# A change to a kernel

A Trainium2 kernel in raw Bass. Each change is traced through the code before it is run; then its result is given, and at the end why.

## The inputs

From the reference program:

~~~python
kernel_name = 'mk_seq_postln_d1_jaxref_r4_2717a1'
~~~

The reference program's inputs, by name, type and shape:

~~~text
L0_attn_x: float32 [16, 1024, 256]
L0_attn_Wq: float32 [256, 256]
L0_attn_bq: float32 [256]
L0_attn_Wk: float32 [256, 256]
L0_attn_bk: float32 [256]
L0_attn_Wv: float32 [256, 256]
L0_attn_bv: float32 [256]
L0_attn_Wo: float32 [256, 256]
L0_attn_bo: float32 [256]
L0_ffn_W1: float32 [1024, 256]
L0_ffn_b1: float32 [1024]
L0_ffn_W2: float32 [256, 1024]
L0_ffn_b2: float32 [256]
~~~

## The kernel

This version passes the check below. Parts that the changes do not touch are left out, as marked.

~~~python
import numpy as np
import concourse.bass as bass
from concourse import mybir
from contextlib import ExitStack
B, S, D = 16, 1024, 256
H, HD = 16, 16
F = 1024
P = 128
G = 4
HG = H // G
TQ = S // G
TL = TQ // P
TT = S // P
KC = D // P
FT = F // P
QH = 2
NQ = S // QH
STEPS = QH * TT
VW = HD + 1
PARTS = 3
TERMS = 6
ROWS = TERMS * HD
MROWS = 2
Q_PARTS = [0, 0, 1, 1, 0, 2]
K_PARTS = [0, 1, 0, 1, 2, 0]
EPS = 1e-5
NS1 = HG * TT * 2
MAX_AHEAD = 8
PROJ_PIECES = {1: [{2: "e0 e1", 4: "o0 o1", 15: "v0 v1"}],
               2: [{1: "e0 e1", 3: "o0 o1", 5: "v0 v1"},
                   {9: "e0 e1", 11: "o0 o1", 13: "v0 v1"}]}
T_PIECES = {6: "t1a", 8: "t1b", 10: "t2", 12: "t3a t3b", 18: "t4",
            20: "f0 f1", 22: "f2 f3", 24: "f4 f5", 26: "f6 f7",
            28: "g0 g1", 29: "g2 g3", 30: "g4 g5", 31: "g6 g7"}
MX_SLOT = 16
FIRST_NORM = {(12, 1): "sum 0", (13, 0): "sum 1", (13, 1): "stats 0", (14, 0): "stats 1", (14, 1): "moments 0",
              (16, 1): "norm 0", (17, 0): "norm 1"}
SECOND_NORM = {(0, 0): "sum 0", (0, 1): "sum 1", (1, 0): "stats 0", (1, 1): "stats 1", (2, 0): "moments 0"}
LOW_MAXIMA_AT = (17, 1)
def projected(b, g):
    if isinstance(b, int) and b == 0 and g < 2:
        return [(1, 2 * g), (1, 2 * g + 1)]
    batch, quarter = (b + 1, g + 2) if g < 2 else (b + 2, g - 2)
    return [] if isinstance(batch, int) and batch >= B else [(batch, quarter)]
def pieces(b, g, slot, tail, maxima):
    found = []
    proj = projected(b, g)
    for at, table in zip(proj, PROJ_PIECES.get(len(proj), [])):
        found += [("proj", at, p) for p in table.get(slot, "").split()]
    if tail:
        found += [("tail", (b - 1, g), p) for p in T_PIECES.get(slot, "").split()]
    if maxima and slot == MX_SLOT:
        found.append(("mx", (b + (g + 1) // G, (g + 1) % G), "mx"))
    return found
def maximum_tiles(b, g, n, last):
    per = NS1 // (4 * STEPS)
    before = 4 * (STEPS - MAX_AHEAD)
# ... lines 58 to 64 left out
END_STEPS = """new t1a, old f0, old f1, new t1b, old f2, old f3, new t2, old f4, old f5, new t3a, new t3b, old f6, old f7,
# ... lines 66 to 68 left out
def end_steps():
    for quarter in range(G + 1):
        for step in END_STEPS.split(", "):
            kind, name = step.strip().split(" ", 1)
            at = quarter if kind == "new" else quarter - 1
            if 0 <= at < G:
                yield kind, at, name
def wait_used(engine, semaphore, count):
    if not isinstance(count, int) or count > 0:
        engine.wait_ge(semaphore, count)
def build(nc, x, xt, wqk, bqk, wv, bvc, wo, bo, w1, b1, w2, b2, rope, ident, out):
# ... lines 80 to 82 left out
    ALU = mybir.AluOpType
    ACT = mybir.ActivationFunctionType
    AX = mybir.AxisListType
    qk_d = nc.dram_tensor("qk_parts", (B, 2, D, PARTS, S), bf16).ap()
    v_d = nc.dram_tensor("v_ones", (B, G, P, TT * HG * VW), fp32).ap()
    at_d = nc.dram_tensor("attention", (B, G, P, S), fp32).ap()
    m_d = nc.dram_tensor("maxima", (B, G, MROWS, HG * S), bf16).ap()
    with ExitStack() as ctx:
        def sb(name, shape, dt=fp32):
            return ctx.enter_context(nc.sbuf_tensor(name, shape, dt))
        def pb(name, shape):
            return ctx.enter_context(nc.psum_tensor(name, shape, fp32))
        def sem(name):
            return ctx.enter_context(nc.semaphore(name))
        id_sb = sb("id_sb", [P, P])
        ones = sb("ones", [P, P])
        wqk_sb = sb("wqk_sb", [P, KC, 2, 2, P])
        bqk_sb = sb("bqk_sb", [P, 2, 2])
        wv_sb = sb("wv_sb", [P, KC, D])
        wo_sb = sb("wo_sb", [P, KC, D])
        w1_sb = sb("w1_sb", [P, KC, F], fp32r)
        w2_sb = sb("w2_sb", [P, FT, D], fp32r)
        b1_sb = sb("b1_sb", [P, FT])
        bvc_sb = sb("bvc_sb", [P, KC])
# ... lines 107 to 110 left out
        asum = sb("asum", [P, 2])
        thr = sb("thr", [P, 2, 2])
        xt_sb = sb("xt_sb", [P, KC, TQ])
        ev_sb = sb("ev_sb", [P, 2, TQ])
        od_sb = sb("od_sb", [P, 2, TQ])
        ec = sb("ec", [P, 2, TQ])
        os_ = sb("os_", [P, 2, TQ])
        es = sb("es", [P, 2, TQ])
        oc = sb("oc", [P, 2, TQ])
        rot = sb("rot", [P, 2, 2, TQ])
        rest = sb("rest", [P, 2, 2, TQ])
        parts = sb("parts", [P, 2, 2, PARTS, TQ], bf16)
        v_st = sb("v_st", [P, G, TL, HG, VW])
        qa = [sb(f"qa{i}", [P, HG, S], bf16) for i in range(G)]
        ka = [sb(f"ka{i}", [P, HG, S], bf16) for i in range(G)]
# ... lines 126 to 131 left out
        at_sb = sb("at_sb", [P, G, TQ])
        rden = sb("rden", [P, TL, H])
        att = sb("att", [P, TL, D])
# ... lines 135 to 147 left out
        y2 = sb("y2", [P, TL, D])
        st2 = sb("st2", [P, TL, 6])
        mv2 = sb("mv2", [P, TL, 2])
        ve2 = sb("ve2", [P, TL])
        rstd2 = sb("rstd2", [P, TL])
        res = sb("res", [P, TL, D])
        sc = [pb(f"sc{i}", [P, 2, NQ]) for i in range(2)]
        ms = [pb(f"ms{i}", [P, 512]) for i in range(2)]
        ob = pb("ob", [P, NQ])
        job = pb("job", [P, 512])
        names = """weights_loaded rope_loaded bias_spread bias_ready bias_folded consts_loaded w1_loaded w2_loaded abs_summed sums_ready thresholds_set thr_half signs_done ternary_done
            ones_set rows_set powers_set xt_loaded even_ready even_taken odd_ready odd_taken v_ready v_taken roped products
            rotated rest_done mid_done parts_done parts_stored v_stored
            m_stored m_loaded s1_ready s1_taken max_done mx_ready high_done mx_taken
# ... lines 162 to 169 left out
        def upto(b, g, each, n):
            return b * (G * each) + (g * each + n)
        block = ctx.enter_context(nc.Block())
        QK_DMAS = 2 * TERMS
        def bank_of(name, end):
            if end and name[0] == "f":
                pair = int(name[1]) // 2 % 2
                return f"sc{pair}", sc[pair][:, 0, :]
            if end and name[0] == "g":
                return "ms0", ms[0][:, :]
            return "job", job[:, :]
        def rotate(wait, engine, b, g):
            tt = engine.tensor_tensor
            cos = cs_sb[:, 0, :, g * TQ:(g + 1) * TQ]
            sin = cs_sb[:, 1, :, g * TQ:(g + 1) * TQ]
            wait_used(wait, s["roped"], upto(b, g, 2, 0))
            wait.wait_ge(s["even_taken"], upto(b, g, 1, 1))
            tt(ec[:, :, :], ev_sb[:, :, :], cos, ALU.mult).then_inc(s["products"], 1)
            tt(es[:, :, :], ev_sb[:, :, :], sin, ALU.mult).then_inc(s["products"], 1)
            wait.wait_ge(s["odd_taken"], upto(b, g, 1, 1))
            tt(os_[:, :, :], od_sb[:, :, :], sin, ALU.mult).then_inc(s["products"], 1)
            tt(oc[:, :, :], od_sb[:, :, :], cos, ALU.mult).then_inc(s["products"], 1)
            wait.wait_ge(s["products"], upto(b, g, 4, 4))
            wait_used(wait, s["parts_stored"], upto(b, g, 32, 0))
            wait_used(wait, s["parts_done"], upto(b, g, 1, 0))
            tt(rot[:, :, 0, :], ec[:, :, :], os_[:, :, :], ALU.subtract)
            tt(rot[:, :, 1, :], es[:, :, :], oc[:, :, :], ALU.add)
            tt(parts[:, :, 0, 0, :], ec[:, :, :], os_[:, :, :], ALU.subtract).then_inc(s["roped"], 1)
            tt(parts[:, :, 1, 0, :], es[:, :, :], oc[:, :, :], ALU.add).then_inc(s["roped"], 1)
        def split(wait, engine, b, g):
            tt = engine.tensor_tensor
            wait.wait_ge(s["roped"], upto(b, g, 2, 2))
            tt(rest[:, :, :, :], rot[:, :, :, :], parts[:, :, :, 0, :], ALU.subtract).then_inc(s["rest_done"], 1)
            tt(parts[:, :, :, 1, :], rot[:, :, :, :], parts[:, :, :, 0, :], ALU.subtract).then_inc(s["mid_done"], 1)
            wait.wait_ge(s["rest_done"], upto(b, g, 1, 1))
            wait.wait_ge(s["mid_done"], upto(b, g, 1, 1))
            tt(parts[:, :, :, 2, :], rest[:, :, :, :], parts[:, :, :, 1, :], ALU.subtract).then_inc(s["parts_done"], 1)
        @block.sync
        def _(sp):
            def proj_in(b, g):
                wait_used(sp, s["v_ready"], upto(b, g, 1, 0))
                sp.dma_start(xt_sb[:, :, :], xt[b].rearrange("(c p) t -> p c t", p=P)[:, :, g * TQ:(g + 1) * TQ]
                             ).then_inc(s["xt_loaded"], 16)
            def proj_out(b, g):
                sp.wait_ge(s["v_taken"], upto(b, g, 1, 1))
                sp.dma_start(v_d[b].rearrange("g p n -> p g n")[:, :, g * TL * HG * VW:(g + 1) * TL * HG * VW],
                             v_st[:, :, :, :, :].rearrange("p g t h c -> p g (t h c)")).then_inc(s["v_stored"], 16)
                sp.wait_ge(s["parts_done"], upto(b, g, 1, 1))
                for i in range(2):
                    sp.dma_start(
                        qk_d[b, i].rearrange("(p e) a t -> p (e a) t", e=2)[:, :, g * TQ:(g + 1) * TQ],
                        parts[:, i].rearrange("p e a t -> p (e a) t")).then_inc(s["parts_stored"], 16)
            def load_qk(b, g):
                if g == 0:
                    sp.wait_ge(s["v_stored"], upto(b, G, 16, 0))
                    sp.wait_ge(s["parts_stored"], upto(b, G, 32, 0))
                for i, dst, order in ((1, ka[g], K_PARTS), (0, qa[g], Q_PARTS)):
                    rows = qk_d[b, i, g * HG * HD:(g + 1) * HG * HD].rearrange("(h r) a t -> a r h t", r=HD)
                    for n, a in enumerate(order):
                        sp.dma_start(dst[n * HD:(n + 1) * HD, :, :], rows[a]).then_inc(qk_loaded[g], 16)
            def load_v(b, g):
                sp.dma_start(v_sb[g % 2][:, :, :, :].rearrange("p t h c -> p (t h c)"), v_d[b, g]
                             ).then_inc(v_loaded[g % 2], 16)
            def move_maxima(b, g):
                sp.wait_ge(s["mx_taken"], upto(b, g, 1, 1))
                sp.dma_start(m_d[b, g].rearrange("m (r c) -> r m c", c=P), nm[:, :, :]).then_inc(s["m_stored"], 16)
                sp.wait_ge(s["m_stored"], upto(b, g, 16, 16))
                sp.dma_start(qa[g][ROWS:ROWS + MROWS, :, :].rearrange("p h t -> p (h t)"), m_d[b, g]
                             ).then_inc(s["m_loaded"], 16)
            def store_attention(b, g, qh):
                sp.wait_ge(s["o_taken"], upto(b, g, QH, qh + 1))
                sp.dma_start(at_d[b, g, :, qh * NQ:(qh + 1) * NQ], at_st[qh][:, :]).then_inc(at_stored[qh], 16)
# ... lines 242 to 252 left out
                             ).then_inc(s["at_loaded"], 16)
            def tail_out(b, g):
                sp.wait_ge(s["res_done"], upto(b, g, 1, 1))
                sp.dma_start(out[b, g * TQ:(g + 1) * TQ].rearrange("(t p) f -> p t f", p=P), res[:, :, :]
                             ).then_inc(s["out_stored"], 16)
            def unit(b, g, tail, last, first, tail_before):
                proj = projected(b, g)
                if proj:
                    proj_in(*proj[0])
                if not (first and g == 0):
                    store_attention(b + (g - 1) // G, (g - 1) % G, 1)
                if tail:
                    tail_in(b - 1, g)
                if not (last and g >= 2):
                    load_qk(b + (g + 2) // G, (g + 2) % G)
                if not (last and g == G - 1):
                    load_v(b + (g + 1) // G, (g + 1) % G)
                if tail if g else tail_before:
                    tail_out(b - 1 + (g - 1) // G, (g - 1) % G)
                if len(proj) > 1:
                    proj_in(*proj[1])
                if proj:
                    proj_out(*proj[0])
                if not (last and g == G - 1):
                    move_maxima(b + (g + 1) // G, (g + 1) % G)
                store_attention(b, g, 0)
                if len(proj) > 1:
                    proj_out(*proj[1])
            def batch(b, tail=True, last=False, first=False, tail_before=True):
                for g in range(G):
                    unit(b, g, tail, last, first, tail_before)
            proj_in(0, 0)
            sp.dma_start(wqk_sb[:, :, :, :, :], wqk).then_inc(s["weights_loaded"], 16)
            sp.dma_start(bqk_sb[:, :, :], bqk).then_inc(s["weights_loaded"], 16)
            sp.dma_start(wv_sb[:, :, :], wv.rearrange("(c p) f -> p c f", p=P)).then_inc(s["weights_loaded"], 16)
            sp.dma_start(cs_sb[:, :, :, :], rope).then_inc(s["rope_loaded"], 16)
            sp.dma_start(prob[0][:, :, :].rearrange("p h q -> p (h q)").rearrange("p (c f) -> p c f", c=KC),
                         w1.rearrange("(c p) f -> p c f", p=P)).then_inc(s["w1_loaded"], 16)
            sp.dma_start(prob[1][:, :, :].rearrange("p h q -> p (h q)").rearrange("p (c f) -> p c f", c=FT),
                         w2.rearrange("(c p) f -> p c f", p=P)).then_inc(s["w2_loaded"], 16)
            sp.dma_start(id_sb[:, :], ident).then_inc(s["consts_loaded"], 16)
            sp.dma_start(wo_sb[:, :, :], wo.rearrange("(c p) f -> p c f", p=P)).then_inc(s["consts_loaded"], 16)
            sp.dma_start(bo_sb[:, :], bo.partition_broadcast(P)).then_inc(s["consts_loaded"], 16)
            sp.dma_start(b2_sb[:, :], b2.partition_broadcast(P)).then_inc(s["consts_loaded"], 16)
            sp.dma_start(b1_sb[:, :], b1).then_inc(s["consts_loaded"], 16)
            sp.dma_start(bvc_sb[:, :], bvc).then_inc(s["consts_loaded"], 16)
            for g in range(G):
                if g < G - 1:
                    proj_in(0, g + 1)
                proj_out(0, g)
            sp.wait_ge(s["abs_summed"], 2)
            load_qk(0, 0)
            load_qk(0, 1)
# ... lines 306 to 315 left out
            for g in range(G + 1):
                if g < G:
                    tail_in(B - 1, g)
                if g > 0:
                    tail_out(B - 1, g - 1)
            sp.wait_ge(s["out_stored"], 16 * B * G)
        @block.tensor
        def _(pe):
            def proj_piece(b, g, name, bank_free):
                kind, i = name[0], int(name[1])
                if name == "e0":
                    pe.wait_ge(s["xt_loaded"], upto(b, g, 16, 16))
                if i == 0:
                    for what, n in bank_free:
                        wait_used(pe, s[what], n)
                for c in range(KC):
                    if kind == "v":
                        last = nc.tensor.matmul(job[:, i * D:(i + 1) * D], xt_sb[:, c, i * P:(i + 1) * P],
                                                wv_sb[:, c, :], start=(c == 0), stop=(c == KC - 1))
                    else:
                        last = nc.tensor.matmul(job[:, i * TQ:(i + 1) * TQ], wqk_sb[:, c, i, "eo".index(kind), :],
                                                xt_sb[:, c, :], start=(c == 0), stop=(c == KC - 1))
                full = {"e": "even", "o": "odd", "v": "v"}[kind]
                if i == 1:
                    last.then_inc(s[full + "_ready"], 1)
                return [(full + "_taken", upto(b, g, 1, 1))]
# ... lines 342 to 401 left out
            def maximum(b, g, tiles):
                for n in tiles:
                    j, qt, kh = n // (2 * TT), n // 2 % TT, n % 2
                    if n == 0:
                        pe.wait_ge(qk_loaded[g], b * (16 * QK_DMAS) + 16 * QK_DMAS)
                    if not (isinstance(b, int) and upto(b, g, NS1, n) < 2):
                        pe.wait_ge(s["s1_taken"], upto(b, g, NS1, n - 1))
                    nc.tensor.matmul(ms[n % 2][:, :], qa[g][0:ROWS, j, qt * P:(qt + 1) * P],
                                     ka[g][0:ROWS, j, kh * 512:(kh + 1) * 512], start=True, stop=True
                                     ).then_inc(s["s1_ready"], 1)
            def transpose_maxima(b, g, name, bank_free):
                for what, n in bank_free:
                    wait_used(pe, s[what], n)
                pe.wait_ge(s["max_done"], upto(b, g, 1, 1))
                nc.tensor.transpose(job[0:HG * TT, 0:P], mx[:, :], id_sb[:, :]).then_inc(s["mx_ready"], 1)
                return [("mx_taken", upto(b, g, 1, 1))]
# ... lines 418 to 428 left out
            def weigh(b, g, st_):
                qh, tt = st_ // TT, st_ % TT
                if st_ == 0:
                    pe.wait_ge(v_loaded[g % 2], b * 32 + (g // 2 + 1) * 16)
                    if isinstance(b, int) and b == 0 and g == 0:
                        pe.wait_ge(s["ob_zero"], 1)
                pe.wait_ge(s["exp_done"], upto(b, g, 2 * STEPS, 2 * st_ + 2))
                if tt == 0:
                    wait_used(pe, s["o_taken"], upto(b, g, QH, qh))
                for j in range(HG):
                    last = nc.tensor.matmul(ob[32 * j:32 * j + VW, :], v_sb[g % 2][:, tt, j, :], prob[st_ % 2][:, j, :],
                                            start=(tt == 0), stop=(tt == TT - 1))
                last.then_inc(s["pv_done"], 1)
            def run(jobs, free):
                for stage, at, name in jobs:
                    piece = {"mx": transpose_maxima, "proj": proj_piece, "tail": tail_piece}[stage]
                    free = piece(*at, name, free)
                return free
            def batch(b, tail=True, last=False, first=False):
                free = [("mx_taken", upto(b, 0, 1, 1))] + ([("t6_taken", upto(b, 0, TL, -G * TL))] if tail else [])
                for g in range(G):
                    nxt = not (last and g == G - 1)
                    for st_ in range(STEPS):
                        jobs = [pieces(b, g, 2 * st_ + half, tail, nxt) for half in range(2)]
                        tiles = [maximum_tiles(b, g, 4 * st_ + n, last) for n in range(4)]
                        scores(b, g, st_, 0, first)
                        maximum(*tiles[0])
                        if jobs[0]:
                            free = run(jobs[0], free)
                            maximum(*tiles[1])
                            scores(b, g, st_, 1, first)
                        else:
                            scores(b, g, st_, 1, first)
                            maximum(*tiles[1])
                        free = run(jobs[1], free)
                        maximum(*tiles[2])
                        if st_ > 0:
                            weigh(b, g, st_ - 1)
                        elif not (first and g == 0):
                            weigh(b + (g - 1) // G, (g - 1) % G, STEPS - 1)
                        maximum(*tiles[3])
            pe.wait_ge(s["ones_set"], 1)
            pe.wait_ge(s["weights_loaded"], 48)
            free = []
            for g in range(G):
                for name in ("e0", "e1", "o0", "o1", "v0", "v1"):
# ... lines 475 to 477 left out
            nc.tensor.matmul(job[:, 0:2], ones[:, :], asum[:, :], start=True, stop=True).then_inc(s["sums_ready"], 1)
            maximum(0, 0, range(NS1))
            pe.wait_ge(s["consts_loaded"], 96)
            pe.wait_ge(s["bias_spread"], KC)
            pe.wait_ge(s["thr_half"], 1)
            for c in range(KC):
                last = nc.tensor.matmul(job[:, 0:D], res[:, c, 0:P], wo_sb[:, c, :], start=(c == 0), stop=(c == KC - 1))
            last.then_inc(s["bias_ready"], 1)
            transpose_maxima(0, 0, "mx", [("bias_folded", 1)])
            pe.wait_ge(s["ternary_done"], 2)
            pe.wait_ge(s["rows_set"], G)
            batch(0, tail=False, first=True)
            batch(1)
# ... lines 491 to 503 left out
        def _(act):
            def exps(b, g, st_, pair):
                act.wait_ge(s["s2_ready"], upto(b, g, 2 * STEPS, 2 * st_ + pair + 1))
                if pair == 0 and not (isinstance(b, int) and b == 0 and g == 0 and st_ < 2):
                    act.wait_ge(s["pv_done"], upto(b, g, STEPS, st_ - 1))
                nc.scalar.activation(prob[st_ % 2][:, 2 * pair:2 * pair + 2, :], sc[pair][:, :, :], ACT.Exp
                                     ).then_inc(s["exp_done"], 1)
            def take_outputs(b, g, qh):
                act.wait_ge(s["pv_done"], upto(b, g, STEPS, (qh + 1) * TT))
                wait_used(act, at_stored[qh], upto(b, g, 16, 0))
                nc.scalar.activation(at_st[qh][:, :], ob[:, :], ACT.Copy).then_inc(s["o_taken"], 1)
            def proj_piece(b, g, name):
                if name == "v1":
                    act.wait_ge(s["v_ready"], upto(b, g, 1, 1))
                    wait_used(act, s["v_stored"], upto(b, g, 16, 0))
                    for tl in range(TL):
                        done = nc.scalar.activation(
                            v_st[:, :, tl, :, 0:HD],
                            job[:, tl * D:(tl + 1) * D].rearrange("p (g h c) -> p g h c", g=G, h=HG), ACT.Copy)
                    done.then_inc(s["v_taken"], 1)
                if name not in ("e1", "o1"):
                    return
                eo = "eo".index(name[0])
                full = ("even", "odd")[eo]
                act.wait_ge(s[full + "_ready"], upto(b, g, 1, 1))
                wait_used(act, s["products"], upto(b, g, 4, 0))
                for i in range(2):
                    done = nc.scalar.activation((ev_sb, od_sb)[eo][:, i, :], job[:, i * TQ:(i + 1) * TQ], ACT.Identity,
                                                bias=bqk_sb[:, i, eo:eo + 1])
                done.then_inc(s[full + "_taken"], 1)
# ... lines 534 to 551 left out
            def batch(b, tail=True, first=False):
                for g in range(G):
                    for st_ in range(STEPS):
                        for half in range(2):
                            exps(b, g, st_, half)
                            if st_ == TT + 1 and half == 0:
                                take_outputs(b, g, 0)
                            if st_ == 1 and half == 0 and not (first and g == 0):
                                take_outputs(b + (g - 1) // G, (g - 1) % G, 1)
                            for stage, at, name in pieces(b, g, 2 * st_ + half, tail, False):
                                {"proj": proj_piece, "tail": tail_piece}[stage](*at, name)
            act.wait_ge(s["weights_loaded"], 48)
            act.wait_ge(s["ones_set"], 1)
            for g in range(G):
                for name in ("e1", "o1", "v1"):
                    proj_piece(0, g, name)
                if g < 2:
                    act.wait_ge(s[("w1_loaded", "w2_loaded")[g]], 16)
                    nc.scalar.activation(qa[g][:, 0:2, :].rearrange("p h q -> p (h q)"),
                                         prob[g][:, :, :].rearrange("p h q -> p (h q)"),
                                         ACT.Abs, accum_out=asum[:, g:g + 1]).then_inc(s["abs_summed"], 1)
            act.wait_ge(s["consts_loaded"], 96)
            act.wait_ge(s["ternary_done"], 2)
            batch(0, tail=False, first=True)
# ... lines 576 to 584 left out
        def _(dve):
            def maximum(b, g, tiles):
                for n in tiles:
                    if n == 0:
                        wait_used(dve, s["max_done"], upto(b, g, 1, 0))
                    dve.wait_ge(s["s1_ready"], upto(b, g, NS1, n + 1))
                    nc.vector.reduce_max(mxp[:, n % 2, n // 2:n // 2 + 1], ms[n % 2][:, :], AX.X
                                         ).then_inc(s["s1_taken"], 1)
            def combine(b, g):
                dve.wait_ge(s["s1_taken"], upto(b, g, NS1, NS1))
                wait_used(dve, s["mx_ready"], upto(b, g, 1, 0))
                nc.vector.tensor_tensor(mx[:, :], mxp[:, 0, :], mxp[:, 1, :], ALU.max).then_inc(s["max_done"], 1)
            def take_maxima(b, g):
                dve.wait_ge(s["mx_ready"], upto(b, g, 1, 1))
                wait_used(dve, s["m_stored"], upto(b, g, 16, 0))
                nc.vector.tensor_scalar(nm[:, 0, :], job[0:HG * TT, 0:P], -1.0, None, ALU.mult
                                        ).then_inc(s["high_done"], 1)
            def take_low_maxima(b, g):
                dve.wait_ge(s["high_done"], upto(b, g, 1, 1))
                nc.vector.scalar_tensor_tensor(out=nm[:, 1, :], in0=job[0:HG * TT, 0:P], scalar=-1.0, in1=nm[:, 0, :],
                                               op0=ALU.mult, op1=ALU.subtract).then_inc(s["mx_taken"], 1)
            def statistics(b, g, tl, src_done, src, stats, tag):
                dve.wait_ge(s[src_done], upto(b, g, TL, tl + 1))
                if tl:
                    dve.wait_ge(s["stats" + tag], upto(b, g, TL, tl))
                nc.vector.bn_stats(stats[:, tl, :], src[:, tl, :]).then_inc(s["stats" + tag], 1)
# ... lines 611 to 632 left out
            def add_residual(b, g, tl, product, other_done, other, dst, bank):
                dve.wait_ge(s[product + "_ready"], upto(b, g, 1, 1))
                dve.wait_ge(s[other_done], upto(b, g, 1, 1))
                nc.vector.tensor_tensor(dst[:, tl, :], bank[:, tl * D:(tl + 1) * D], other[:, tl, :], ALU.add
                                        ).then_inc(s[product + "_taken"], 1)
# ... lines 638 to 652 left out
            def second_norm(b, g, step, end=False):
                if step is None:
                    return
                kind, tl = step.split()[0], int(step.split()[-1])
                if kind == "sum":
                    wait_used(dve, s["res_done"], upto(b, g, 1, 0))
                    add_residual(b, g, tl, "t6", "h1b_done", h1b, y2, bank_of("g7", end)[1])
                elif kind == "stats":
                    statistics(b, g, tl, "t6_taken", y2, st2, "2_done")
                else:
                    moments_of(b, g, st2, mv2, ve2, "2_done")
            def batch(b, tail=True, last=False, tail_before=True):
                for g in range(G):
                    nxt = not (last and g == G - 1)
                    before = b - 1 + (g - 1) // G, (g - 1) % G
                    for slot in range(2 * STEPS):
                        for part in range(2):
                            maximum(*maximum_tiles(b, g, 2 * slot + part, last))
                            if part and nxt and slot == 2 * (STEPS - MAX_AHEAD) - 1:
                                combine(b + (g + 1) // G, (g + 1) % G)
                            if tail if g else tail_before:
                                second_norm(*before, SECOND_NORM.get((slot, part)))
                            if tail:
                                first_norm(b - 1, g, FIRST_NORM.get((slot, part)))
                            if nxt and (slot, part) == LOW_MAXIMA_AT:
                                take_low_maxima(b + (g + 1) // G, (g + 1) % G)
                        for stage, at, name in pieces(b, g, slot, tail, nxt):
                            if stage == "mx":
                                take_maxima(*at)
                            elif stage == "tail":
                                tail_piece(*at, name)
            nc.vector.memset(ob[:, :], 0.0).then_inc(s["ob_zero"], 1)
            nc.vector.memset(v_st[:, :, :, :, :].rearrange("p g t h c -> p (g t h c)"), 1.0)
            nc.vector.memset(ones[:, :], 1.0).then_inc(s["ones_set"], 1)
            for i in range(G):
                nc.vector.memset(ka[i][ROWS:ROWS + MROWS, :, :], 1.0).then_inc(s["rows_set"], 1)
            dve.wait_ge(s["ones_set"], 1)
            dve.wait_ge(s["weights_loaded"], 48)
            dve.wait_ge(s["rope_loaded"], 16)
            for g in range(G):
                rotate(dve, nc.vector, 0, g)
                split(dve, nc.vector, 0, g)
            dve.wait_ge(s["sums_ready"], 1)
            nc.vector.tensor_scalar(thr[:, 1, :], job[:, 0:2], 1.0 / (D * F), EPS, ALU.mult, ALU.add
                                    ).then_inc(s["thr_half"], 1)
            dve.wait_ge(s["thr_half"], 1)
            nc.vector.tensor_scalar(thr[:, 0, :], thr[:, 1, :], 0.5, None, ALU.mult).then_inc(s["thr_half"], 1)
            dve.wait_ge(s["thr_half"], 2)
            nc.vector.tensor_scalar(thr[:, 1, :], thr[:, 0, :], -1.0, None, ALU.mult).then_inc(s["thresholds_set"], 1)
            dve.wait_ge(s["thresholds_set"], 1)
            for i, w in enumerate((w1_sb, w2_sb)):
# ... lines 704 to 707 left out
                nc.vector.tensor_scalar(below, raw, thr[:, 1, i:i + 1], None, ALU.is_lt).then_inc(s["signs_done"], 1)
                dve.wait_ge(s["signs_done"], i + 1)
                nc.vector.scalar_tensor_tensor(out=w[:, :, :].rearrange("p c f -> p (c f)"), in0=raw, scalar=thr[:, 0, i:i + 1], in1=below,
                                               op0=ALU.is_gt, op1=ALU.subtract).then_inc(s["ternary_done"], 1)
            maximum(0, 0, range(NS1))
            combine(0, 0)
            dve.wait_ge(s["consts_loaded"], 96)
            for c in range(KC):
                nc.vector.tensor_scalar(res[:, c, 0:P], ones[:, :], bvc_sb[:, c:c + 1], None, ALU.mult
                                        ).then_inc(s["bias_spread"], 1)
            dve.wait_ge(s["bias_ready"], 1)
            nc.vector.tensor_tensor(bo_sb[:, :], job[:, 0:D], bo_sb[:, :], ALU.add).then_inc(s["bias_folded"], 1)
            take_maxima(0, 0)
            take_low_maxima(0, 0)
# ... lines 722 to 737 left out
        def _(pool):
            def add_bias(b, g, src_done, n, src, bias, dst, used, done):
                pool.wait_ge(s[src_done], n)
                wait_used(pool, s[used], upto(b, g, TL, 0))
                for tl in range(TL):
                    last = nc.gpsimd.tensor_tensor(dst[:, tl, :], src[:, tl, :], bias[:, :], ALU.add)
                last.then_inc(s[done], 1)
            def sum_x(b, g):
                add_bias(b, g, "xn_loaded", upto(b, g, 16, 16), xn, bo_sb, xb, "t3_taken", "xb_done")
            def sum_h1(b, g):
                add_bias(b, g, "h1_done", upto(b, g, TL, TL), h1, b2_sb, h1b, "t6_taken", "h1b_done")
            def power(b, g, var, dst, tag):
                pool.wait_ge(s["var" + tag], upto(b, g, TL, TL))
                nc.gpsimd.tensor_tensor(dst[:, :], var[:, :], half_sb[:, :], ALU.pow).then_inc(s["rstd" + tag], 1)
            def low_parts(b, g, tiles):
                for f in tiles:
                    pool.wait_ge(s["f_taken"], upto(b, g, FT, f + 1))
                    pool.wait_ge(s["hid_high"], upto(b, g, FT, f + 1))
                    nc.gpsimd.tensor_tensor(hid_r[1][:, f, :], hid[f % 2][:, :], hid_r[0][:, f, :], ALU.subtract
                                            ).then_inc(s["hid_low"], 1)
            def finish_second_norm(b, g):
                power(b, g, ve2, rstd2, "2_done")
                pool.wait_ge(s["rstd2_done"], upto(b, g, 1, 1))
                wait_used(pool, s["out_stored"], upto(b, g, 16, 0))
                each = [P, TL, D]
                nc.gpsimd.tensor_tensor(res[:, :, :], y2[:, :, :], mv2[:, :, 0:1].broadcast_to(each), ALU.subtract
                                        ).then_inc(s["centred"], 1)
                pool.wait_ge(s["centred"], upto(b, g, 1, 1))
                nc.gpsimd.tensor_tensor(res[:, :, :], res[:, :, :], rstd2[:, :].unsqueeze(2).broadcast_to(each), ALU.mult
                                        ).then_inc(s["res_done"], 1)
            def unit(b, g, tail, tail_before):
                proj = projected(b, g)
                if tail if g else tail_before:
                    finish_second_norm(b - 1 + (g - 1) // G, (g - 1) % G)
                if tail:
                    sum_x(b - 1, g)
                for at in proj:
                    rotate(pool, nc.gpsimd, *at)
                    split(pool, nc.gpsimd, *at)
                if tail:
                    power(b - 1, g, ve, rstd, "_done")
                    sum_h1(b - 1, g)
                    low_parts(b - 1, g, range(FT))
            def batch(b, tail=True, tail_before=True):
                for g in range(G):
                    unit(b, g, tail, tail_before)
            nc.gpsimd.memset(half_sb[:, :], -0.5).then_inc(s["powers_set"], 1)
            pool.wait_ge(s["consts_loaded"], 96)
            pool.wait_ge(s["rope_loaded"], 16)
            pool.wait_ge(s["powers_set"], 1)
            pool.wait_ge(s["bias_folded"], 1)
            batch(0, tail=False, tail_before=False)
            batch(1, tail_before=False)
# ... lines 791 to 805 left out
def rope_table():
    one = np.float32(1.0)
# ... lines 808 to 812 left out
    return np.ascontiguousarray(np.tile(table, (H, 1, 1, 1)).astype(np.float32))
def kernel(**inputs):
# ... lines 815 to 817 left out
    def pairs(w):
        return np.moveaxis(w.reshape(H, HD // 2, 2, *w.shape[1:]), 2, 0).reshape(2, P, *w.shape[1:])
    wqk = np.stack([pairs(a["L0_attn_Wq"]), pairs(a["L0_attn_Wk"])])
    wqk = wqk.reshape(2, 2, P, KC, P).transpose(4, 3, 0, 1, 2)
# ... lines 822 to 840 left out
    args = [nc.dram_tensor(n, v.shape, mybir.dt.from_np(v.dtype), kind="ExternalInput").ap() for n, v in arrays.items()]
    args.append(nc.dram_tensor("out", (B, S, D), mybir.dt.float32, kind="ExternalOutput").ap())
# ... lines 843 to 846 left out
~~~

## The check

Each version is built for the chip and then run in the instruction-level simulator with its race detector on. The run must end, and the outputs must be finite and agree with the reference within bounds. A version can fail by a data race, a semaphore race, a deadlock, NaN or inf, wrong values, a read of memory that it has not written, or a refusal by the build. The simulator fills memory that was never written with NaN and refuses most reads of bytes that still belong to an earlier tile. The race detector takes semaphore waits and drains, with what follows from them, as order. Queue order serves between TensorE's matmuls and transposes, except in the row-tile case below; on another engine it does not order a compute instruction's write after an earlier compute instruction's read, whatever the distance. It also counts as data races, when nothing orders them, two engines on one PSUM bank and 32-partition quadrant, reads included; two matmuls from different row tiles of one tiling mode into one bank and quadrant; and two Pool instructions in which different Q7 cores both read or both write the same 16 partitions, the cores being counted from each operand's start partition. A wait on an engine's compute instruction covers its earlier compute instructions. Most reads of SBUF or PSUM bytes last written under another tensor's name are refused, padding included.

## Change 1, to the kernel above

~~~diff
--- before.py
+++ after.py
@@ -32,6 +32,8 @@
 T_PIECES = {6: "t1a", 8: "t1b", 10: "t2", 12: "t3a t3b", 18: "t4",
             20: "f0 f1", 22: "f2 f3", 24: "f4 f5", 26: "f6 f7",
             28: "g0 g1", 29: "g2 g3", 30: "g4 g5", 31: "g6 g7"}
+SPLIT_SLOT = 28
+SECOND_SPLIT_SLOT = 6
 MX_SLOT = 16
 FIRST_NORM = {(12, 1): "sum 0", (13, 0): "sum 1", (13, 1): "stats 0", (14, 0): "stats 1", (14, 1): "moments 0",
               (16, 1): "norm 0", (17, 0): "norm 1"}
@@ -42,6 +44,8 @@
         return [(1, 2 * g), (1, 2 * g + 1)]
     batch, quarter = (b + 1, g + 2) if g < 2 else (b + 2, g - 2)
     return [] if isinstance(batch, int) and batch >= B else [(batch, quarter)]
+def projected_next(b, g):
+    return projected(b + (g + 1) // G, (g + 1) % G)[:1]
 def pieces(b, g, slot, tail, maxima):
     found = []
     proj = projected(b, g)
@@ -96,9 +100,9 @@
             return ctx.enter_context(nc.semaphore(name))
         id_sb = sb("id_sb", [P, P])
         ones = sb("ones", [P, P])
-        wqk_sb = sb("wqk_sb", [P, KC, 2, 2, P])
+        wqk_r = [sb(f"wqk_r{i}", [P, KC, 2, 2, P], fp32r) for i in range(2)]
         bqk_sb = sb("bqk_sb", [P, 2, 2])
-        wv_sb = sb("wv_sb", [P, KC, D])
+        wv_r = [sb(f"wv_r{i}", [P, KC, D], fp32r) for i in range(2)]
         wo_sb = sb("wo_sb", [P, KC, D])
         w1_sb = sb("w1_sb", [P, KC, F], fp32r)
         w2_sb = sb("w2_sb", [P, FT, D], fp32r)
@@ -111,14 +115,12 @@
         asum = sb("asum", [P, 2])
         thr = sb("thr", [P, 2, 2])
         xt_sb = sb("xt_sb", [P, KC, TQ])
+        xt_r = [sb(f"xt_r{i}", [P, KC, TQ], fp32r) for i in range(2)]
         ev_sb = sb("ev_sb", [P, 2, TQ])
         od_sb = sb("od_sb", [P, 2, TQ])
-        ec = sb("ec", [P, 2, TQ])
         os_ = sb("os_", [P, 2, TQ])
-        es = sb("es", [P, 2, TQ])
         oc = sb("oc", [P, 2, TQ])
         rot = sb("rot", [P, 2, 2, TQ])
-        rest = sb("rest", [P, 2, 2, TQ])
         parts = sb("parts", [P, 2, 2, PARTS, TQ], bf16)
         v_st = sb("v_st", [P, G, TL, HG, VW])
         qa = [sb(f"qa{i}", [P, HG, S], bf16) for i in range(G)]
@@ -150,12 +152,13 @@
         mv2 = sb("mv2", [P, TL, 2])
         ve2 = sb("ve2", [P, TL])
         rstd2 = sb("rstd2", [P, TL])
-        res = sb("res", [P, TL, D])
+        wqk_raw = at_sb[:, :, :].rearrange("p g t -> p (g t)")
+        wv_raw = att[:, :, :].rearrange("p t f -> p (t f)")
         sc = [pb(f"sc{i}", [P, 2, NQ]) for i in range(2)]
         ms = [pb(f"ms{i}", [P, 512]) for i in range(2)]
         ob = pb("ob", [P, NQ])
         job = pb("job", [P, 512])
-        names = """weights_loaded rope_loaded bias_spread bias_ready bias_folded consts_loaded w1_loaded w2_loaded abs_summed sums_ready thresholds_set thr_half signs_done ternary_done
+        names = """weights_loaded weights_high weights_low xt_high xt_low rope_loaded bias_spread bias_ready bias_folded consts_loaded w1_loaded w2_loaded abs_summed sums_ready thresholds_set thr_half signs_done ternary_done
             ones_set rows_set powers_set xt_loaded even_ready even_taken odd_ready odd_taken v_ready v_taken roped products
             rotated rest_done mid_done parts_done parts_stored v_stored
             m_stored m_loaded s1_ready s1_taken max_done mx_ready high_done mx_taken
@@ -183,31 +186,31 @@
             cos = cs_sb[:, 0, :, g * TQ:(g + 1) * TQ]
             sin = cs_sb[:, 1, :, g * TQ:(g + 1) * TQ]
             wait_used(wait, s["roped"], upto(b, g, 2, 0))
+            wait_used(wait, s["parts_done"], upto(b, g, 1, 0))
             wait.wait_ge(s["even_taken"], upto(b, g, 1, 1))
-            tt(ec[:, :, :], ev_sb[:, :, :], cos, ALU.mult).then_inc(s["products"], 1)
-            tt(es[:, :, :], ev_sb[:, :, :], sin, ALU.mult).then_inc(s["products"], 1)
+            tt(rot[:, :, 0, :], ev_sb[:, :, :], cos, ALU.mult).then_inc(s["products"], 1)
+            tt(rot[:, :, 1, :], ev_sb[:, :, :], sin, ALU.mult).then_inc(s["products"], 1)
             wait.wait_ge(s["odd_taken"], upto(b, g, 1, 1))
             tt(os_[:, :, :], od_sb[:, :, :], sin, ALU.mult).then_inc(s["products"], 1)
             tt(oc[:, :, :], od_sb[:, :, :], cos, ALU.mult).then_inc(s["products"], 1)
             wait.wait_ge(s["products"], upto(b, g, 4, 4))
             wait_used(wait, s["parts_stored"], upto(b, g, 32, 0))
-            wait_used(wait, s["parts_done"], upto(b, g, 1, 0))
-            tt(rot[:, :, 0, :], ec[:, :, :], os_[:, :, :], ALU.subtract)
-            tt(rot[:, :, 1, :], es[:, :, :], oc[:, :, :], ALU.add)
-            tt(parts[:, :, 0, 0, :], ec[:, :, :], os_[:, :, :], ALU.subtract).then_inc(s["roped"], 1)
-            tt(parts[:, :, 1, 0, :], es[:, :, :], oc[:, :, :], ALU.add).then_inc(s["roped"], 1)
+            tt(parts[:, :, 0, 0, :], rot[:, :, 0, :], os_[:, :, :], ALU.subtract)
+            tt(parts[:, :, 1, 0, :], rot[:, :, 1, :], oc[:, :, :], ALU.add)
+            tt(rot[:, :, 0, :], rot[:, :, 0, :], os_[:, :, :], ALU.subtract).then_inc(s["roped"], 1)
+            tt(rot[:, :, 1, :], rot[:, :, 1, :], oc[:, :, :], ALU.add).then_inc(s["roped"], 1)
         def split(wait, engine, b, g):
             tt = engine.tensor_tensor
             wait.wait_ge(s["roped"], upto(b, g, 2, 2))
-            tt(rest[:, :, :, :], rot[:, :, :, :], parts[:, :, :, 0, :], ALU.subtract).then_inc(s["rest_done"], 1)
             tt(parts[:, :, :, 1, :], rot[:, :, :, :], parts[:, :, :, 0, :], ALU.subtract).then_inc(s["mid_done"], 1)
+            tt(rot[:, :, :, :], rot[:, :, :, :], parts[:, :, :, 0, :], ALU.subtract).then_inc(s["rest_done"], 1)
             wait.wait_ge(s["rest_done"], upto(b, g, 1, 1))
             wait.wait_ge(s["mid_done"], upto(b, g, 1, 1))
-            tt(parts[:, :, :, 2, :], rest[:, :, :, :], parts[:, :, :, 1, :], ALU.subtract).then_inc(s["parts_done"], 1)
+            tt(parts[:, :, :, 2, :], rot[:, :, :, :], parts[:, :, :, 1, :], ALU.subtract).then_inc(s["parts_done"], 1)
         @block.sync
         def _(sp):
             def proj_in(b, g):
-                wait_used(sp, s["v_ready"], upto(b, g, 1, 0))
+                wait_used(sp, s["xt_low"], upto(b, g, 1, 0))
                 sp.dma_start(xt_sb[:, :, :], xt[b].rearrange("(c p) t -> p c t", p=P)[:, :, g * TQ:(g + 1) * TQ]
                              ).then_inc(s["xt_loaded"], 16)
             def proj_out(b, g):
@@ -253,12 +256,12 @@
                              ).then_inc(s["at_loaded"], 16)
             def tail_out(b, g):
                 sp.wait_ge(s["res_done"], upto(b, g, 1, 1))
-                sp.dma_start(out[b, g * TQ:(g + 1) * TQ].rearrange("(t p) f -> p t f", p=P), res[:, :, :]
+                sp.dma_start(out[b, g * TQ:(g + 1) * TQ].rearrange("(t p) f -> p t f", p=P), y2[:, :, :]
                              ).then_inc(s["out_stored"], 16)
             def unit(b, g, tail, last, first, tail_before):
                 proj = projected(b, g)
-                if proj:
-                    proj_in(*proj[0])
+                if len(proj) > 1:
+                    proj_in(*proj[1])
                 if not (first and g == 0):
                     store_attention(b + (g - 1) // G, (g - 1) % G, 1)
                 if tail:
@@ -269,10 +272,10 @@
                     load_v(b + (g + 1) // G, (g + 1) % G)
                 if tail if g else tail_before:
                     tail_out(b - 1 + (g - 1) // G, (g - 1) % G)
-                if len(proj) > 1:
-                    proj_in(*proj[1])
                 if proj:
                     proj_out(*proj[0])
+                for at in projected_next(b, g):
+                    proj_in(*at)
                 if not (last and g == G - 1):
                     move_maxima(b + (g + 1) // G, (g + 1) % G)
                 store_attention(b, g, 0)
@@ -282,9 +285,9 @@
                 for g in range(G):
                     unit(b, g, tail, last, first, tail_before)
             proj_in(0, 0)
-            sp.dma_start(wqk_sb[:, :, :, :, :], wqk).then_inc(s["weights_loaded"], 16)
+            sp.dma_start(wqk_raw.rearrange("p (c i e m) -> p c i e m", c=KC, i=2, e=2), wqk).then_inc(s["weights_loaded"], 16)
             sp.dma_start(bqk_sb[:, :, :], bqk).then_inc(s["weights_loaded"], 16)
-            sp.dma_start(wv_sb[:, :, :], wv.rearrange("(c p) f -> p c f", p=P)).then_inc(s["weights_loaded"], 16)
+            sp.dma_start(wv_raw.rearrange("p (c f) -> p c f", c=KC), wv.rearrange("(c p) f -> p c f", p=P)).then_inc(s["weights_loaded"], 16)
             sp.dma_start(cs_sb[:, :, :, :], rope).then_inc(s["rope_loaded"], 16)
             sp.dma_start(prob[0][:, :, :].rearrange("p h q -> p (h q)").rearrange("p (c f) -> p c f", c=KC),
                          w1.rearrange("(c p) f -> p c f", p=P)).then_inc(s["w1_loaded"], 16)
@@ -297,8 +300,7 @@
             sp.dma_start(b1_sb[:, :], b1).then_inc(s["consts_loaded"], 16)
             sp.dma_start(bvc_sb[:, :], bvc).then_inc(s["consts_loaded"], 16)
             for g in range(G):
-                if g < G - 1:
-                    proj_in(0, g + 1)
+                proj_in((g + 1) // G, (g + 1) % G)
                 proj_out(0, g)
             sp.wait_ge(s["abs_summed"], 2)
             load_qk(0, 0)
@@ -324,17 +326,19 @@
             def proj_piece(b, g, name, bank_free):
                 kind, i = name[0], int(name[1])
                 if name == "e0":
-                    pe.wait_ge(s["xt_loaded"], upto(b, g, 16, 16))
+                    pe.wait_ge(s["xt_low"], upto(b, g, 1, 1))
                 if i == 0:
                     for what, n in bank_free:
                         wait_used(pe, s[what], n)
-                for c in range(KC):
+                terms = [(c, wp, xp) for c in range(KC) for wp, xp in ((0, 0), (1, 0), (0, 1))]
+                for n, (c, wp, xp) in enumerate(terms):
+                    ends = {"start": n == 0, "stop": n == len(terms) - 1}
                     if kind == "v":
-                        last = nc.tensor.matmul(job[:, i * D:(i + 1) * D], xt_sb[:, c, i * P:(i + 1) * P],
-                                                wv_sb[:, c, :], start=(c == 0), stop=(c == KC - 1))
+                        last = nc.tensor.matmul(job[:, i * D:(i + 1) * D], xt_r[xp][:, c, i * P:(i + 1) * P],
+                                                wv_r[wp][:, c, :], **ends)
                     else:
-                        last = nc.tensor.matmul(job[:, i * TQ:(i + 1) * TQ], wqk_sb[:, c, i, "eo".index(kind), :],
-                                                xt_sb[:, c, :], start=(c == 0), stop=(c == KC - 1))
+                        last = nc.tensor.matmul(job[:, i * TQ:(i + 1) * TQ], wqk_r[wp][:, c, i, "eo".index(kind), :],
+                                                xt_r[xp][:, c, :], **ends)
                 full = {"e": "even", "o": "odd", "v": "v"}[kind]
                 if i == 1:
                     last.then_inc(s[full + "_ready"], 1)
@@ -468,7 +472,7 @@
                             weigh(b + (g - 1) // G, (g - 1) % G, STEPS - 1)
                         maximum(*tiles[3])
             pe.wait_ge(s["ones_set"], 1)
-            pe.wait_ge(s["weights_loaded"], 48)
+            pe.wait_ge(s["weights_low"], 2)
             free = []
             for g in range(G):
                 for name in ("e0", "e1", "o0", "o1", "v0", "v1"):
@@ -481,7 +485,7 @@
             pe.wait_ge(s["bias_spread"], KC)
             pe.wait_ge(s["thr_half"], 1)
             for c in range(KC):
-                last = nc.tensor.matmul(job[:, 0:D], res[:, c, 0:P], wo_sb[:, c, :], start=(c == 0), stop=(c == KC - 1))
+                last = nc.tensor.matmul(job[:, 0:D], y2[:, c, 0:P], wo_sb[:, c, :], start=(c == 0), stop=(c == KC - 1))
             last.then_inc(s["bias_ready"], 1)
             transpose_maxima(0, 0, "mx", [("bias_folded", 1)])
             pe.wait_ge(s["ternary_done"], 2)
@@ -512,6 +516,10 @@
                 act.wait_ge(s["pv_done"], upto(b, g, STEPS, (qh + 1) * TT))
                 wait_used(act, at_stored[qh], upto(b, g, 16, 0))
                 nc.scalar.activation(at_st[qh][:, :], ob[:, :], ACT.Copy).then_inc(s["o_taken"], 1)
+            def split_x(b, g):
+                act.wait_ge(s["xt_loaded"], upto(b, g, 16, 16))
+                wait_used(act, s["v_ready"], upto(b, g, 1, 0))
+                nc.scalar.activation(xt_r[0][:, :, :], xt_sb[:, :, :], ACT.Copy).then_inc(s["xt_high"], 1)
             def proj_piece(b, g, name):
                 if name == "v1":
                     act.wait_ge(s["v_ready"], upto(b, g, 1, 1))
@@ -560,11 +568,23 @@
                                 take_outputs(b + (g - 1) // G, (g - 1) % G, 1)
                             for stage, at, name in pieces(b, g, 2 * st_ + half, tail, False):
                                 {"proj": proj_piece, "tail": tail_piece}[stage](*at, name)
+                            if 2 * st_ + half == SECOND_SPLIT_SLOT:
+                                for at in projected(b, g)[1:]:
+                                    split_x(*at)
+                            if 2 * st_ + half == SPLIT_SLOT:
+                                for at in projected_next(b, g):
+                                    split_x(*at)
             act.wait_ge(s["weights_loaded"], 48)
+            for w, raw in ((wqk_r, wqk_raw), (wv_r, wv_raw)):
+                high = w[0][:, :, :, :, :].rearrange("p c i e m -> p (c i e m)") if w is wqk_r else (
+                    w[0][:, :, :].rearrange("p c f -> p (c f)"))
+                nc.scalar.activation(high, raw, ACT.Copy).then_inc(s["weights_high"], 1)
+            split_x(0, 0)
             act.wait_ge(s["ones_set"], 1)
             for g in range(G):
                 for name in ("e1", "o1", "v1"):
                     proj_piece(0, g, name)
+                split_x((g + 1) // G, (g + 1) % G)
                 if g < 2:
                     act.wait_ge(s[("w1_loaded", "w2_loaded")[g]], 16)
                     nc.scalar.activation(qa[g][:, 0:2, :].rearrange("p h q -> p (h q)"),
@@ -655,7 +675,7 @@
                     return
                 kind, tl = step.split()[0], int(step.split()[-1])
                 if kind == "sum":
-                    wait_used(dve, s["res_done"], upto(b, g, 1, 0))
+                    wait_used(dve, s["out_stored"], upto(b, g, 16, 0))
                     add_residual(b, g, tl, "t6", "h1b_done", h1b, y2, bank_of("g7", end)[1])
                 elif kind == "stats":
                     statistics(b, g, tl, "t6_taken", y2, st2, "2_done")
@@ -684,10 +704,12 @@
             nc.vector.memset(ob[:, :], 0.0).then_inc(s["ob_zero"], 1)
             nc.vector.memset(v_st[:, :, :, :, :].rearrange("p g t h c -> p (g t h c)"), 1.0)
             nc.vector.memset(ones[:, :], 1.0).then_inc(s["ones_set"], 1)
-            for i in range(G):
-                nc.vector.memset(ka[i][ROWS:ROWS + MROWS, :, :], 1.0).then_inc(s["rows_set"], 1)
+            for n, (w, raw) in enumerate(((wqk_r, wqk_raw), (wv_r, wv_raw))):
+                high, low = (part[:, :, :, :, :].rearrange("p c i e m -> p (c i e m)") if n == 0 else
+                             part[:, :, :].rearrange("p c f -> p (c f)") for part in w)
+                dve.wait_ge(s["weights_high"], n + 1)
+                nc.vector.tensor_tensor(low, raw, high, ALU.subtract).then_inc(s["weights_low"], 1)
             dve.wait_ge(s["ones_set"], 1)
-            dve.wait_ge(s["weights_loaded"], 48)
             dve.wait_ge(s["rope_loaded"], 16)
             for g in range(G):
                 rotate(dve, nc.vector, 0, g)
@@ -713,7 +735,7 @@
             combine(0, 0)
             dve.wait_ge(s["consts_loaded"], 96)
             for c in range(KC):
-                nc.vector.tensor_scalar(res[:, c, 0:P], ones[:, :], bvc_sb[:, c:c + 1], None, ALU.mult
+                nc.vector.tensor_scalar(y2[:, c, 0:P], ones[:, :], bvc_sb[:, c:c + 1], None, ALU.mult
                                         ).then_inc(s["bias_spread"], 1)
             dve.wait_ge(s["bias_ready"], 1)
             nc.vector.tensor_tensor(bo_sb[:, :], job[:, 0:D], bo_sb[:, :], ALU.add).then_inc(s["bias_folded"], 1)
@@ -742,6 +764,10 @@
                 for tl in range(TL):
                     last = nc.gpsimd.tensor_tensor(dst[:, tl, :], src[:, tl, :], bias[:, :], ALU.add)
                 last.then_inc(s[done], 1)
+            def split_x(b, g):
+                pool.wait_ge(s["xt_high"], upto(b, g, 1, 1))
+                nc.gpsimd.tensor_tensor(xt_r[1][:, :, :], xt_sb[:, :, :], xt_r[0][:, :, :], ALU.subtract
+                                        ).then_inc(s["xt_low"], 1)
             def sum_x(b, g):
                 add_bias(b, g, "xn_loaded", upto(b, g, 16, 16), xn, bo_sb, xb, "t3_taken", "xb_done")
             def sum_h1(b, g):
@@ -758,12 +784,11 @@
             def finish_second_norm(b, g):
                 power(b, g, ve2, rstd2, "2_done")
                 pool.wait_ge(s["rstd2_done"], upto(b, g, 1, 1))
-                wait_used(pool, s["out_stored"], upto(b, g, 16, 0))
                 each = [P, TL, D]
-                nc.gpsimd.tensor_tensor(res[:, :, :], y2[:, :, :], mv2[:, :, 0:1].broadcast_to(each), ALU.subtract
+                nc.gpsimd.tensor_tensor(y2[:, :, :], y2[:, :, :], mv2[:, :, 0:1].broadcast_to(each), ALU.subtract
                                         ).then_inc(s["centred"], 1)
                 pool.wait_ge(s["centred"], upto(b, g, 1, 1))
-                nc.gpsimd.tensor_tensor(res[:, :, :], res[:, :, :], rstd2[:, :].unsqueeze(2).broadcast_to(each), ALU.mult
+                nc.gpsimd.tensor_tensor(y2[:, :, :], y2[:, :, :], rstd2[:, :].unsqueeze(2).broadcast_to(each), ALU.mult
                                         ).then_inc(s["res_done"], 1)
             def unit(b, g, tail, tail_before):
                 proj = projected(b, g)
@@ -773,15 +798,23 @@
                     sum_x(b - 1, g)
                 for at in proj:
                     rotate(pool, nc.gpsimd, *at)
+                    if at == proj[0] and len(proj) > 1:
+                        split_x(*proj[1])
                     split(pool, nc.gpsimd, *at)
                 if tail:
                     power(b - 1, g, ve, rstd, "_done")
                     sum_h1(b - 1, g)
                     low_parts(b - 1, g, range(FT))
+                for at in projected_next(b, g):
+                    split_x(*at)
             def batch(b, tail=True, tail_before=True):
                 for g in range(G):
                     unit(b, g, tail, tail_before)
             nc.gpsimd.memset(half_sb[:, :], -0.5).then_inc(s["powers_set"], 1)
+            for n in range(G + 1):
+                split_x(n // G, n % G)
+            for i in range(G):
+                nc.gpsimd.memset(ka[i][ROWS:ROWS + MROWS, :, :], 1.0).then_inc(s["rows_set"], 1)
             pool.wait_ge(s["consts_loaded"], 96)
             pool.wait_ge(s["rope_loaded"], 16)
             pool.wait_ge(s["powers_set"], 1)
~~~

### Trace

1. The hunks, in order.
- `SPLIT_SLOT = 28`, `SECOND_SPLIT_SLOT = 6` and `projected_next` are new.
- `wqk_sb` and `wv_sb` become fp32r pairs `wqk_r`, `wv_r`; `xt_r` is a new pair; `ec`, `es`, `rest`, `res` go.
- `wqk_raw` views `at_sb`, `wv_raw` views `att`; semaphores `weights_high`, `weights_low`, `xt_high`, `xt_low` are new.
- `rotate`: the even products go into `rot`, the `parts_done` wait moves up, `parts` is written first, then `rot` in place.
- `split`: `rot` replaces `rest`, in place, after the write of `parts[:, :, :, 1, :]`.
- SP: `proj_in` waits on `xt_low`; `tail_out` stores `y2`; `proj_in` calls move; weights load into the raw views; the prologue also loads (1, 0).
- PE: waits on `xt_low` and `weights_low`; six matmuls per piece into `job`; the bias matmul reads `y2`.
- ACT: `split_x` writes `xt_r[0]`; weight copies write `wqk_r[0]`, `wv_r[0]`.
- DVE: `second_norm` waits on `out_stored`; low weight parts; the `ka` memsets and the `weights_loaded` wait go; the bias spread writes `y2`.
- Pool: `split_x` writes `xt_r[1]`; `finish_second_norm` works in place on `y2`; the `ka` memsets arrive here.

2. Does SBUF use grow? Bytes per partition added: second `wqk_r` 2·2·2·128·4 = 4096, second `wv_r` 2·256·4 = 2048, two `xt_r` 4096, total 10240. Removed: `ec` 2048, `es` 2048, `rest` 4096, `res` 2048, total 10240. The net is zero.

3. Shapes and names of the staging views. `at_sb` is G·TQ = 1024 elements, and `wqk` needs 2·2·2·128 = 1024. `att` is TL·D = 512, and `wv` needs KC·D = 512. The DMAs write them under their own tensor names, fp32 to fp32, so no cast is asked of the SP queue. ACT reads them after `weights_loaded >= 48`, all three increments. DVE reads them after `weights_high >= n + 1`, which follows from that ACT wait, so the removed DVE `weights_loaded` wait is covered. The later writers of `at_sb` and `att` sit in `tail_in` and `tail_piece`, which are left out.

4. Operand legality. All new ACT, DVE and Pool operands are SBUF tensors starting at partition 0, except the `ka` rows at 96; Pool touches no PSUM. Both operands of each projection matmul are fp32r, with 256 output columns inside the one bank of `job`. `start` is set at n = 0 only, and the group for i = 0 ends before i = 1 begins, so clearing the bits leaves finished data alone. Whether ACT and Pool may write fp32r, the Trainium skill does not say; the printed lines show no ground for a refusal.

5. Does the prologue reach the first `rotate`? SP `proj_in(0, 0)` has count 0 and skips its wait: `xt_loaded` = 16. ACT copies weights (`weights_high` 1, 2), then `split_x(0, 0)` gives `xt_high` = 1. Pool gives `xt_low` = 1. DVE gives `weights_low` = 2. PE runs e0, e1 and raises `even_ready`; ACT raises `even_taken` = 1, and likewise `odd_taken` = 1. DVE enters `rotate(dve, nc.vector, 0, 0)` with every wait met.

6. Reuse of `xt_sb` and `xt_r`. `proj_in` for index k waits `xt_low >= k`; Pool's read k−1 raised it, and Pool had waited on `xt_high`, so ACT's read is covered too. ACT's write of `xt_r[0]` waits `v_ready >= k`, the last matmul of projection k−1; PE's own wait on `xt_low` brings Pool's earlier read of `xt_r[0]` under that. Pool's write of `xt_r[1]` follows `xt_high >= k + 1` and so `v_ready >= k`. Indices run 0 to 4 in the prologue, 5 at slot 6 of unit (0, 0), 6 at slot 28, 7 at slot 6 of (0, 1), then (2, 0) = 8 from `projected_next(0, 1)`. The last is (15, 3) = 63, after which `projected` returns an empty list. The sequence has no gap.

7. The start of `rotate`. The first two products write `rot`, last read by the previous `split`'s third instruction. `wait_used(wait, s["parts_done"], upto(b, g, 1, 0))` now stands before them and orders that pair. `wait_ge(s["products"], upto(b, g, 4, 4))` orders the four products before their readers.

8. The end of `rotate`, at (0, 0) on DVE, after `products >= 4` (the `parts_stored` wait is skipped at count 0):
- A: `tt(parts[:, :, 0, 0, :], rot[:, :, 0, :], os_[:, :, :], ALU.subtract)` reads `rot[:, :, 0, :]`, no increment.
- B: `tt(parts[:, :, 1, 0, :], rot[:, :, 1, :], oc[:, :, :], ALU.add)` reads `rot[:, :, 1, :]`, no increment.
- C: `tt(rot[:, :, 0, :], rot[:, :, 0, :], os_[:, :, :], ALU.subtract)` writes `rot[:, :, 0, :]`.
- D writes `rot[:, :, 1, :]`.
What orders C's write after A's read? No wait or drain stands between them, and A carries no `then_inc` that a wait could use. The check states that queue order, off TensorE, does not order a write after an earlier read at any distance, so B in between does not help. In the earlier version these four read `ec`, `es`, `os_`, `oc` and wrote different tensors. A with C, and B with D, are unordered read–write pairs on the same bytes.

9. `split`. After `roped >= 2`, `tt(parts[:, :, :, 1, :], rot..., parts[:, :, :, 0, :], ...)` reads all of `rot` and raises `mid_done`. The next line, `tt(rot[:, :, :, :], rot[:, :, :, :], ...)`, writes all of `rot`. The wait on `mid_done` comes only after that write. This is a second unordered pair of the same kind, met just after step 8, and both recur for every later projection, on DVE for (0, 1) to (0, 3) and on Pool from (1, 0) on.

10. The Pool `ka` memsets. They follow `split_x(1, 0)` with no wait on `xt_low`. Counted from start partition 96, core 0 writes partitions 96–97, while core 6 of `split_x` writes 96–111 of `xt_r[1]`. By the check's Pool rule this is a possible further data race, reached only after `xt_high` = 5, later than step 8. PE still waits `rows_set >= G`.

11. `y2` in place of `res`. DVE's "sum" waits `out_stored >= 16·k`, which follows `res_done >= k` through `tail_out`. Pool's in-place subtract follows `rstd2_done` and `var2_done`; `moments_of` is left out. The second in-place write waits on `centred`. In the loop, SP issues `tail_out` for k−1 one unit before DVE's sum for k, so no cycle shows. The prologue's bias use of `y2` is ordered by `bias_spread` and `bias_ready`.

12. Weighing. Space is unchanged, no printed operand is illegal, and the prologue reaches `rotate(0, 0)` without a stall. The first fault, certain on every schedule, is the write of `rot` in C after the read in A on DVE with no wait (step 8). The `split` pair (step 9) comes next, and the possible Pool core conflict (step 10) later. The forecast is a data race on `rot`.

Verdict before the run: it fails with a data race (chance of passing: 4 in 100).

### Result

The version failed with a data race.

~~~text
RaceCondition: Serialization hazard (Pool instruction with Q7 core 6 writing SBUF partitions 96-111 then Pool instruction with Q7 core 0 writing SBUF partitions 96-111): the earlier instruction is Pool instruction #11 and engine Pool is only synchronized with Pool instructions through #10 when the current instruction issues; two Q7 cores both reading, or both writing, the same 16 SBUF partitions at the same time can corrupt data and hang the Pool engine (seen on trn2 hardware). Make the Pool engine wait for the earlier instruction's completion before it issues the current one.
Earlier instruction:
I-18966 :  PL TensorTensor wait:S[xt_high]>=5 out=[dt.float32r@xt_r1_set:[[512, 128], [1, 512]]] in=[dt.float32@xt_sb_set:[[512, 128], [1, 512]], dt.float32r@xt_r0_set:[[512, 128], [1, 512]]] op=AluOpType.subtract  update:S[xt_low]++1
Current instruction:
I-18967 :  PL Memset out=[dt.bfloat16@ka0_set+393216:[[4096, 2], [1, 4096]]] mode=Const constant=16256  update:S[rows_set]++1
~~~

## Trying a fix

Step 10 found this fault: instruction #11, I-18966, is its `split_x(1, 0)`, core 6 on 96-111; I-18967 is its `ka[0]` memset, core 0. Pool needs `xt_low` before the memsets and `rows_set` after them. The same patch orders the `rot` pairs of steps 8 and 9.

~~~diff
--- before.py
+++ after.py
@@ -160,5 +160,5 @@
         job = pb("job", [P, 512])
         names = """weights_loaded weights_high weights_low xt_high xt_low rope_loaded bias_spread bias_ready bias_folded consts_loaded w1_loaded w2_loaded abs_summed sums_ready thresholds_set thr_half signs_done ternary_done
-            ones_set rows_set powers_set xt_loaded even_ready even_taken odd_ready odd_taken v_ready v_taken roped products
+            ones_set rows_set powers_set xt_loaded even_ready even_taken odd_ready odd_taken v_ready v_taken roped rope_high products
             rotated rest_done mid_done parts_done parts_stored v_stored
             m_stored m_loaded s1_ready s1_taken max_done mx_ready high_done mx_taken
@@ -196,6 +196,7 @@
             wait.wait_ge(s["products"], upto(b, g, 4, 4))
             wait_used(wait, s["parts_stored"], upto(b, g, 32, 0))
-            tt(parts[:, :, 0, 0, :], rot[:, :, 0, :], os_[:, :, :], ALU.subtract)
-            tt(parts[:, :, 1, 0, :], rot[:, :, 1, :], oc[:, :, :], ALU.add)
+            tt(parts[:, :, 0, 0, :], rot[:, :, 0, :], os_[:, :, :], ALU.subtract).then_inc(s["rope_high"], 1)
+            tt(parts[:, :, 1, 0, :], rot[:, :, 1, :], oc[:, :, :], ALU.add).then_inc(s["rope_high"], 1)
+            wait.wait_ge(s["rope_high"], upto(b, g, 2, 2))
             tt(rot[:, :, 0, :], rot[:, :, 0, :], os_[:, :, :], ALU.subtract).then_inc(s["roped"], 1)
             tt(rot[:, :, 1, :], rot[:, :, 1, :], oc[:, :, :], ALU.add).then_inc(s["roped"], 1)
@@ -204,7 +205,7 @@
             wait.wait_ge(s["roped"], upto(b, g, 2, 2))
             tt(parts[:, :, :, 1, :], rot[:, :, :, :], parts[:, :, :, 0, :], ALU.subtract).then_inc(s["mid_done"], 1)
+            wait.wait_ge(s["mid_done"], upto(b, g, 1, 1))
             tt(rot[:, :, :, :], rot[:, :, :, :], parts[:, :, :, 0, :], ALU.subtract).then_inc(s["rest_done"], 1)
             wait.wait_ge(s["rest_done"], upto(b, g, 1, 1))
-            wait.wait_ge(s["mid_done"], upto(b, g, 1, 1))
             tt(parts[:, :, :, 2, :], rot[:, :, :, :], parts[:, :, :, 1, :], ALU.subtract).then_inc(s["parts_done"], 1)
         @block.sync
@@ -814,6 +815,8 @@
             for n in range(G + 1):
                 split_x(n // G, n % G)
+            pool.wait_ge(s["xt_low"], G + 1)
             for i in range(G):
                 nc.gpsimd.memset(ka[i][ROWS:ROWS + MROWS, :, :], 1.0).then_inc(s["rows_set"], 1)
+            pool.wait_ge(s["rows_set"], G)
             pool.wait_ge(s["consts_loaded"], 96)
             pool.wait_ge(s["rope_loaded"], 16)
~~~

Pool now waits for all five `split_x` calls before the memsets and for all four memsets before later work, so cores 6 and 0 cannot meet. `rope_high` and the moved `mid_done` wait put each `rot` write after its reads, with two increments per projection matching the counts. Each new wait counts instructions already issued, so none can deadlock. The remaining risk is one more semaphore, left-out loops that seed counts, and a later fault in the tail. Chance of passing: 80 in 100.

The patched version passed the check.

The run confirms that the patched version passes the check; it was not run on a chip. The `xt_low` wait cures the reported fault. The patch also adds more order than the message called for: `rope_high` and the moved `mid_done` wait add order inside `rotate` and `split`, on DVE and Pool. Their need is not proven. The try was wrong that Pool needs the `rows_set` wait. Pool's first compute instruction after the memsets is in `rotate` for (1, 0), behind `even_taken >= 5`, and PE begins that projection only after its own wait for `rows_set >= G`, so the memsets were already ordered before it.

## Why change 1 failed

The check and the message decide it: Q7 cores are counted from the operand's start partition, and two Pool instructions in which different cores write one 16-partition group need a wait between them, even on different tensors. Before the change the memsets ran on DVE, where no Q7 cores are involved. The message reports corruption and hangs on trn2, and the Trainium skill, "GPSIMD Engine Reference", confirms that consecutive Pool instructions are no barrier between cores.

The trace in hindsight. The outcome, a data race, was forecast by a wrong cause. Step 10 held the real fault, with the right cores and `xt_high` = 5, but called it only "possible".

Step 12 names the wrong pair: "The first fault, certain on every schedule, is the write of `rot`". ACT's wait for `products >= 12`, before it takes the even outputs of (0, 3), puts DVE's first `rotate` and `split` ahead of `xt_high` = 5, and no report on them came. The check's wording on a write after an earlier read suggests one; nothing printed explains its absence. The patched version orders these pairs, so its pass does not settle whether they needed it.

Step 4's fp32r doubt is settled for the build. Steps 3 and 11 rested partly on left-out lines.

To carry over. When a compute instruction moves onto Pool, count its Q7 cores from each operand's start partition and compare them with the Pool instructions before and after it, whatever tensors they touch. Where different cores both read or both write the same 16 partitions, look for a wait, direct or through other engines, that covers the earlier instruction's completion.
